# A change to a kernel

A Trainium2 kernel in raw Bass. Each change is traced through the code before it is run; then its result is given, and at the end why.

## The inputs

The reference program's inputs, by name, type and shape:

~~~text
L0_attn_x: float32 [16, 512, 128]
L0_attn_sf_w: float32 [128, 128]
L0_attn_sf_b: float32 [128]
L0_attn_mask: float32 [128, 128]
L0_attn_wq: float32 [128, 128]
L0_attn_bq: float32 [128]
L0_attn_wk: float32 [128, 128]
L0_attn_bk: float32 [128]
L0_attn_wv: float32 [128, 128]
L0_attn_bv: float32 [128]
L0_attn_wo: float32 [128, 128]
L0_attn_bo: float32 [128]
L0_attn_ff1_w: float32 [512, 128]
L0_attn_ff1_b: float32 [512]
L0_attn_ff2_w: float32 [128, 512]
L0_attn_ff2_b: float32 [128]
L0_attn_g1: float32 [128]
L0_attn_b1: float32 [128]
L0_attn_g2: float32 [128]
L0_attn_b2: float32 [128]
L0_attn_g3: float32 [128]
L0_attn_b3: float32 [128]
L0_ffn_wg: float32 [32, 128]
L0_ffn_w1: float32 [32, 128, 128]
L0_ffn_w2: float32 [32, 128, 128]
L0_ffn_w3: float32 [32, 128, 128]
L0_ffn_sw1: float32 [128, 128]
L0_ffn_sw2: float32 [128, 128]
L0_ffn_sw3: float32 [128, 128]
~~~

## The kernel

This version passes the check below. Parts that the changes do not touch are left out, as marked.

~~~python
from contextlib import ExitStack
import concourse.bass as bass
from concourse import mybir
FP32 = mybir.dt.float32
BF16 = mybir.dt.bfloat16
I32 = mybir.dt.int32
U32 = mybir.dt.uint32
ALU = mybir.AluOpType
ACT = mybir.ActivationFunctionType
AX = mybir.AxisListType.X
P = 128
NB, SEQ, D = 16, 512, 128
TILES = SEQ // P
NH, DH = 16, 8
FFC = 4
NE, TOPK, GROUPS, TOPG = 32, 4, 8, 4
GE = NE // GROUPS
NTOK = NB * SEQ
CAP = int(1.25 * NTOK * TOPK / NE)
CT = CAP // P
W_AT, ID_AT = D, D + NE
ROW = D + NE + 1
SLOTS = 20
PARTS_Q = (0, 1, 2, 0, 1, 0)
PARTS_K = (0, 0, 0, 1, 1, 2)
NS = len(PARTS_Q)
LN_EPS, SUM_EPS = 1e-5, 1e-9
PE_AT = {"t1": -18, "sf": -15, "t2": -10, "q": -9, "k": -7, "v": -5, "pv": (3, 5, 6, 5), "by_token": 9, "ct": 27, "wo": 29, "t3": 35, "ff1": (36, 37, 37, 38), "ff2": (41, 41, 42, 42), "t4": 48, "logits": 52, "counts": 67}
ACT_AT = {"n1T": -18, "n2T": -10, "q_out": -9, "k_out": -7, "q_part2": -7, "k_part2": -6, "save": 6, "ctT": 28, "n3T": 35, "h1": (36, 37, 37, 38), "x2T": 48, "exp": 55}
DVE_AT = {"stats0": -23, "aggr0": -22, "norm0": -19, "x1": -15, "stats1": -14, "aggr1": -13, "norm1": -11, "v_out": -3, "den": 9, "rden": 10, "ctx": 11, "xm": 29, "stats2": 31, "aggr2": 32, "norm2": 34, "xf": 42, "stats3": 43, "aggr3": 45, "norm3": 47, "lg": 52, "group_max": 53, "group_top": 54, "group_idx": 55, "ex_sum": 56, "rz": 57, "group_eq": 56, "group_left": 57, "masked": 58, "top": 59, "top_idx": 60, "top_eq": 61, "sel": 64, "pos": 68, "weight_sum": 68, "over": 69, "rws": 70, "chosen": 71, "slots8": 72, "idx": 73}
POOL_AT = {"xsf": -23, "rstd0": -22, "rstd1": -12, "x1b": -8, "xfb": -8, "q_less1": -8, "k_less1": -6, "q_less2": -6, "k_less2": -5, "rstd2": 32, "xs": 31, "rstd3": 46, "exs": 54, "sw": 58, "wm": 67, "row": 71, "scatter": (73, 74, 74, 75, 77, 77, 78, 78, 78, 79, 80, 81, 82, 83, 84, 85)}
FAR = 65536.0
class Batch:
    def __init__(self, r, k, copies=2):
        self.r, self.k, self.copies = r, k, copies
        self.n = copies * r + k
        self.par = k % copies
        self.half = r + k // copies
    def shift(self, by):
        return Batch(self.r, self.k + by, self.copies)
    def live(self):
        return not isinstance(self.n, int) or 0 <= self.n < NB
def after(engine, semaphore, value):
    if isinstance(value, int) and value <= 0:
        return
    engine.wait_ge(semaphore, value)
def due(b, slot, at):
    sequence = b.shift(-(at // SLOTS))
    return sequence if at % SLOTS == slot and sequence.live() else None
def done_before(sequence, at, other):
    count = sequence.n - (other - at) // SLOTS
    return min(count, NB) if isinstance(count, int) else count
def run_sequences(engine, iteration):
    for b in range(-2, 6):
        iteration(Batch(0, b))
    with engine.Fori(3, NB // 2 - 1) as r:
        iteration(Batch(r, 0))
        iteration(Batch(r, 1))
    for b in range(NB - 2, NB + 4):
        iteration(Batch(0, b))
def build(nc, x, sfT, maskT, wqT, wkT, wvT, woT, ff1T, ff2T, sf_b, bq, bk, bv, bo, ff1_b, ff2_b,
# ... lines 62 to 64 left out
    slots = nc.dram_tensor("slots", [NE * CAP, ROW], FP32, kind="Internal").ap()
    slots_v = slots.rearrange("(e c p) r -> e p c r", p=P, c=CT)
    ysum = [nc.dram_tensor(f"ysum{i}", [NTOK + CAP, D], FP32, kind="Internal").ap() for i in range(2)]
    ysum_v = [y[0:NTOK, :].rearrange("(b t p) d -> b p t d", p=P, t=TILES) for y in ysum]
    z = nc.dram_tensor("z", [NTOK, D], FP32, kind="Internal").ap()
    z_v = z.rearrange("(b t p) d -> b p t d", p=P, t=TILES)
    xT = nc.dram_tensor("xT", [NB, D, SEQ], FP32, kind="Internal").ap()
    with ExitStack() as ctx:
        place = ctx
        def sb(name, shape, dt=FP32):
            return place.enter_context(nc.sbuf_tensor(name, shape, dt))
        def pair(name, shape, dt=FP32):
            return [sb(f"{name}_{i}", shape, dt) for i in range(2)]
        def sem(name):
            return ctx.enter_context(nc.semaphore(name))
        SFT, MASKT, SFW = sb("SFT", [P, D]), sb("MASKT", [P, D]), sb("SFW", [P, D])
        WQ, WK, WV, WO = sb("WQ", [P, D]), sb("WK", [P, D]), sb("WV", [P, D]), sb("WO", [P, D])
        FF1, FF2 = sb("FF1", [P, FFC * P]), sb("FF2", [P, FFC, D])
        WG = sb("WG", [P, NE])
        SW1, SW2, SW3 = sb("SW1", [P, D]), sb("SW2", [P, D]), sb("SW3", [P, D])
        SFB, BV, BO, FF2B = sb("SFB", [P, D]), sb("BV", [P, D]), sb("BO", [P, D]), sb("FF2B", [P, D])
        BQ, BK, BQS = sb("BQ", [P, 1]), sb("BK", [P, 1]), sb("BQS", [P, 1])
        G1, B1, G2, B2 = sb("G1", [P, 1]), sb("B1", [P, 1]), sb("G2", [P, 1]), sb("B2", [P, 1])
        G3, B3, FF1B = sb("G3", [P, 1]), sb("B3", [P, 1]), sb("FF1B", [P, FFC])
        IDENT = sb("IDENT", [P, P])
        CAUSAL = sb("CAUSAL", [P, 2 * P])
        EARLIER, ALLONE = sb("EARLIER", [P, P], BF16), sb("ALLONE", [P, P], BF16)
        NEGHALF, EPS, ZERO, STEP = (sb(n, [P, TILES]) for n in ("NEGHALF", "EPS", "ZERO", "STEP"))
        IOTA_I = sb("IOTA_I", [P, NE], I32)
        IOTA_E, SLOT0 = sb("IOTA_E", [P, NE]), sb("SLOT0", [P, NE])
        TOK_I, TOK = sb("TOK_I", [P, CT], I32), sb("TOK", [P, CT])
        FILL = sb("FILL", [P, CT, ROW])
        TICK, HOLD, POOL_HOLD = sb("TICK", [P, 1]), sb("HOLD", [P, 9]), sb("POOL_HOLD", [P, TILES])
        HOLDS = pair("HOLDS", [P, 1])
        seq_scope = ExitStack()
        place = seq_scope
        X, X1B, XFB = pair("X", [P, TILES, D]), pair("X1B", [P, TILES, D]), pair("XFB", [P, TILES, D])
        X1 = sb("X1", [P, TILES, D])
        XM = sb("XM", [P, TILES, D])
        XS = sb("XS", [P, TILES, D])
        NORM_C, NORM_D = sb("NORM_C", [P, TILES, D]), sb("NORM_D", [P, TILES, D])
        NORM = [NORM_C, NORM_C, NORM_D]
        NORMT_C, NORMT_D = sb("NORMT_C", [P, SEQ]), sb("NORMT_D", [P, SEQ])
        NORMT = [NORMT_C, NORMT_C, NORMT_D]
        STATS = [sb(f"STATS{i}", [P, TILES, 6]) for i in range(4)]
        MV = [sb(f"MV{i}", [P, TILES, 2]) for i in range(4)]
        VE = [sb(f"VE{i}", [P, TILES]) for i in range(4)]
        RSTD = [sb(f"RSTD{i}", [P, TILES]) for i in range(4)]
        QF, KF = sb("QF", [P, SEQ]), sb("KF", [P, SEQ])
        QP = [sb(f"QP{i}", [P, SEQ], BF16) for i in range(3)]
        KP = [sb(f"KP{i}", [P, SEQ], BF16) for i in range(3)]
        QS, KS = pair("QS", [P, NH, SEQ], BF16), pair("KS", [P, NH, SEQ], BF16)
        VONE = pair("VONE", [P, TILES, NH, DH + 1])
        ATT = pair("ATT", [P, 5, 2, 512])
        OSB = sb("OSB", [P, SEQ])
        DEN, RDEN = sb("DEN", [P, TILES, 4]), sb("RDEN", [P, TILES, 4])
        CTX, CTXT = sb("CTX", [P, TILES, D]), sb("CTXT", [P, SEQ])
        H1 = sb("H1", [P, FFC, SEQ])
        ROWS = pair("ROWS", [P, TILES, ROW])
        X2T = sb("X2T", [P, SEQ])
        LG, ML = sb("LG", [P, TILES, NE]), sb("ML", [P, TILES, NE])
        GM, GM8 = sb("GM", [P, TILES, GROUPS]), sb("GM8", [P, TILES, 8])
        GI, IX = sb("GI", [P, TILES, 8], U32), sb("IX", [P, TILES, 8], U32)
        RMAX, ZSUM, RZ = sb("RMAX", [P, TILES]), sb("ZSUM", [P, TILES]), sb("RZ", [P, TILES])
        NEG, LEFT = sb("NEG", [P, TILES * GROUPS, TOPG]), sb("LEFT", [P, TILES * GROUPS])
        M8 = sb("M8", [P, TILES, 8])
        EQE = sb("EQE", [P, TILES, NE, TOPK])
        SEL = sb("SEL", [P, TILES + 1, NE], BF16)
        EXS, EX, SW, WM = (sb(n, [P, TILES, NE]) for n in ("EXS", "EX", "SW", "WM"))
        WS, WSE, RWS = sb("WS", [P, TILES]), sb("WSE", [P, TILES]), sb("RWS", [P, TILES])
        POS, PB, OVER, PO, PV = (sb(n, [P, TILES, NE]) for n in ("POS", "PB", "OVER", "PO", "PV"))
        CARRY, TOTAL = sb("CARRY", [P, NE]), sb("TOTAL", [P, NE])
        D8 = sb("D8", [P, TILES, 8])
        IDX = pair("IDX", [P, TILES, TOPK], I32)
        SC = ctx.enter_context(nc.psum_tensor("SC", [P, 4, 512], FP32))
        O = ctx.enter_context(nc.psum_tensor("O", [P, 512], FP32))
        LA = ctx.enter_context(nc.psum_tensor("LA", [P, 512], FP32))
        LB = ctx.enter_context(nc.psum_tensor("LB", [P, 512], FP32))
        LC = ctx.enter_context(nc.psum_tensor("LC", [P, 512], FP32))
        const_in, filled = sem("const_in"), sem("filled")
# ... lines 145 to 149 left out
        tok_next = sem("tok_next")
        setup_pool, setup_dve, setup_act = sem("setup_pool"), sem("setup_dve"), sem("setup_act")
        second_zeroed = sem("second_zeroed")
        dve_slots = sem("dve_slots")
# ... lines 154 to 168 left out
        (x2_ready, t4_done, x2T_ready, logits_done, lg_ready, rmax_ready, exs_ready, ex_ready, rz_ready,
         sw_ready, sel_ready, wm_ready, counts_done, pos_ready, carry_ready, rws_ready, row_ready,
         idx_ready) = (sem(n) for n in (
            "x2_ready", "t4_done", "x2T_ready", "logits_done", "lg_ready", "rmax_ready", "exs_ready", "ex_ready",
            "rz_ready", "sw_ready", "sel_ready", "wm_ready", "counts_done", "pos_ready", "carry_ready",
            "rws_ready", "row_ready", "idx_ready"))
        consts = [(SFT[:, :], sfT), (MASKT[:, :], maskT), (WQ[:, :], wqT), (WK[:, :], wkT), (WV[:, :], wvT),
                  (WO[:, :], woT), (FF1[:, :], ff1T), (FF2[:, :, :], ff2T.rearrange("(c f) d -> f c d", f=P)),
                  (WG[:, :], wgT), (SW1[:, :], sw1), (SW2[:, :], sw2), (SW3[:, :], sw3),
                  (SFB[:, :], sf_b.partition_broadcast(P)), (BV[:, :], bv.partition_broadcast(P)),
                  (BO[:, :], bo.partition_broadcast(P)), (FF2B[:, :], ff2_b.partition_broadcast(P)),
                  (BQ[:, :], bq), (BK[:, :], bk), (G1[:, :], g1), (B1[:, :], b1), (G2[:, :], g2),
                  (B2[:, :], b2), (G3[:, :], g3), (B3[:, :], b3), (FF1B[:, :], ff1_b)]
        CONST_IN = 16 * len(consts)
        SETUP_POOL, SETUP_DVE = 16, 10
        WHOLE = NTOK // CAP
        FILLS = NE + WHOLE + 3
        STACKED = 16 * 2 * NS
        SENT = 16 * TILES * TOPK
        seq_block = seq_scope.enter_context(nc.Block())
        @seq_block.sync
        def _(sp):
            sp.dma_start(X[0][:, :, :], x_v[0]).then_inc(x_in[0], 16)
            for dst, src in consts[0::2]:
                sp.dma_start(dst, src).then_inc(const_in, 16)
            def iteration(b):
                c, e, nxt = b.shift(1), b.shift(-2), b.shift(2)
                if nxt.live() and not (isinstance(nxt.n, int) and nxt.n == 0):
                    after(sp, x_used, nxt.n - 1)
                    sp.dma_start(X[nxt.par][:, :, :], x_v[bass.ds(nxt.n, 1)].rearrange("o p t d -> (o p) t d")
                                 ).then_inc(x_in[nxt.par], 16)
                if e.live():
                    sp.wait_ge(x2_ready, e.n + 1)
                    sp.dma_start(ysum_v[0][bass.ds(e.n, 1)].rearrange("o p t d -> (o p) t d"),
                                 ROWS[e.par][:, :, 0:D]).then_inc(y_stored[e.par], 16)
                    sp.wait_ge(x2T_ready, e.n + 1)
                    sp.dma_start(xT[bass.ds(e.n, 1)].rearrange("o d t -> (o d) t"), X2T[:, :]).then_inc(xT_saved, 16)
                if c.live():
                    after(sp, sc_ready, SLOTS * (c.n - 1))
                    if isinstance(c.n, int) and c.n == 1:
                        sp.wait_ge(second_zeroed, 2)
                    for stack, parts, order, ready in (
                            (QS, QP, PARTS_Q, (q01_ready, q2_ready, q3_ready)),
                            (KS, KP, PARTS_K, (k01_ready, k2_ready, k3_ready))):
                        for part in range(3):
                            sp.wait_ge(ready[part], c.n + 1)
                            for at in range(NS):
                                if order[at] == part:
                                    sp.dma_start(
                                        stack[c.par][DH * at:DH * (at + 1), :, :],
                                        parts[part][:, :].rearrange_multi_partition(
                                            "(d h) t -> d h t", d=DH).to_physical()
                                    ).then_inc(stack_in[c.par], 16)
            run_sequences(sp, iteration)
        @seq_block.gpsimd
        def _(pool):
            nc.gpsimd.memset(IDENT[:, :], 0.0).then_inc(setup_pool, 1)
            nc.gpsimd.memset(CAUSAL[:, :], 1.0).then_inc(setup_pool, 1)
# ... lines 227 to 229 left out
            nc.gpsimd.memset(ZERO[:, :], 0.0).then_inc(setup_pool, 1)
            nc.gpsimd.memset(STEP[:, :], float(SEQ)).then_inc(setup_pool, 1)
            nc.gpsimd.iota(IOTA_I[:, :], pattern=[[1, NE]], base=0, channel_multiplier=0).then_inc(setup_pool, 1)
            nc.gpsimd.iota(TOK_I[:, :], pattern=[[P, CT]], base=0, channel_multiplier=1).then_inc(setup_pool, 1)
# ... lines 234 to 244 left out
            nc.gpsimd.tensor_scalar(SLOT0[:, :], IOTA_E[:, :], float(CAP), 1.0, ALU.mult, ALU.add
                                    ).then_inc(setup_pool, 1)
            nc.gpsimd.memset(KS[0][:, :, :], 0.0).then_inc(setup_pool, 1)
            pool.wait_ge(const_in, CONST_IN)
            last_slot = pool.to_reg(NE * CAP - 1)
            def rstd(i, b):
                pool.wait_ge(aggr_done[i], b.n + 1)
                nc.gpsimd.tensor_tensor(VE[i][:, :], MV[i][:, :, 1], EPS[:, :], ALU.add).then_inc(eps_added[i], 1)
                pool.wait_ge(eps_added[i], b.n + 1)
                nc.gpsimd.tensor_tensor(RSTD[i][:, :], VE[i][:, :], NEGHALF[:, :], ALU.pow
                                        ).then_inc(rstd_ready[i], 1)
            def row_bc(vec):
                return vec[:, :].unsqueeze(1).to_broadcast([P, TILES, D])
            def scatter(f, at):
                tile, k = divmod(at, TOPK)
                if at == 0:
# ... lines 261 to 270 left out
            def iteration(b):
                for s in range(SLOTS):
                    if isinstance(b.n, int) and b.n == -1 and s in (4, 14):
                        nc.gpsimd.memset((QS, KS)[s == 14][1][:, :, :], 0.0).then_inc(second_zeroed, 1)
                    if c := due(b, s, POOL_AT["xsf"]):
                        pool.wait_ge(x_in[c.par], 16 * (c.half + 1))
# ... lines 277 to 331 left out
                    if f := due(b, s, POOL_AT["row"]):
# ... lines 333 to 337 left out
                        nc.gpsimd.tensor_tensor(ROWS[f.par][:, :, ID_AT], TOK[:, 0:TILES], ZERO[:, :], ALU.add
                                                ).then_inc(row_ready, 1)
                    for at in range(TILES * TOPK):
                        if f := due(b, s, POOL_AT["scatter"][at]):
                            scatter(f, at)
            run_sequences(pool, iteration)
        @seq_block.vector
        def _(dve):
            ticks = [0]
            def base(b):
                return (b.n + 2) * SLOTS
            nc.vector.memset(FILL[:, :, :], 0.0).then_inc(setup_dve, 1)
            nc.vector.memset(ALLONE[:, :], 1.0).then_inc(setup_dve, 1)
            nc.vector.memset(SEL[:, :, :], 0.0).then_inc(setup_dve, 1)
            nc.vector.memset(CARRY[:, :], 0.0).then_inc(setup_dve, 1)
            nc.vector.memset(O[:, :], 0.0).then_inc(setup_dve, 1)
            nc.vector.memset(QS[0][:, :, :], 0.0).then_inc(setup_dve, 1)
            dve.wait_ge(setup_pool, SETUP_POOL)
            for i in range(2):
                nc.vector.memset(VONE[i][:, :, :, DH:DH + 1], 1.0).then_inc(setup_dve, 1)
            dve.wait_ge(setup_dve, 1)
            nc.vector.tensor_scalar(FILL[:, :, ID_AT], TOK[:, :], float(NTOK), None, ALU.add).then_inc(setup_dve, 1)
            dve.wait_ge(const_in, CONST_IN)
            nc.vector.tensor_tensor(SFW[:, :], SFT[:, :], MASKT[:, :], ALU.mult).then_inc(setup_dve, 1)
            def hold(place):
                nc.vector.memset(HOLD[:, place:place + 1], 0.0)
            def stats(i, src):
                for t in range(TILES):
                    last = nc.vector.bn_stats(STATS[i][:, t, :], src[:, t, :])
                return last
            def aggregate(i):
                hold(i)
                for t in range(TILES):
                    last = nc.vector.bn_aggr(MV[i][:, t, :], STATS[i][:, t, :])
                last.then_inc(aggr_done[i], 1)
            def normalise(i, dst, src, b):
                dve.wait_ge(rstd_ready[i], b.n + 1)
                for t in range(TILES):
                    last = nc.vector.tensor_scalar(dst[:, t, 0:D], src[:, t, :], MV[i][:, t, 0:1],
                                                   RSTD[i][:, t:t + 1], ALU.subtract, ALU.mult)
                return last
            def tiles(psum):
                return psum[:, :].rearrange("p (t d) -> p t d", t=TILES)
            def mask_group(b, s):
                hg, j = divmod(s, 5)
# ... lines 383 to 398 left out
            def context(b, hg, step):
                lc = LC[:, :].rearrange("p (t h r) -> p t h r", t=TILES, h=4)
                if step == 0:
                    dve.wait_ge(ot_done, 4 * b.n + hg + 1)
                    return nc.vector.tensor_scalar(DEN[:, :, :], lc[:, :, :, DH], SUM_EPS, None, ALU.add)
                if step == 1:
                    return nc.vector.reciprocal(RDEN[:, :, :], DEN[:, :, :])
                dst = CTX[:, :, 4 * DH * hg:4 * DH * (hg + 1)].rearrange("p t (h c) -> p t h c", h=4)
                if hg == 0:
                    after(dve, ct_done, b.n)
                nc.vector.tensor_tensor(dst, lc[:, :, :, 0:DH],
                                        RDEN[:, :, :].unsqueeze(3).to_broadcast([P, TILES, 4, DH]),
                                        ALU.mult).then_inc(ctx_ready, 1)
                return None
            def iteration(b):
                for s in range(SLOTS):
# ... lines 415 to 437 left out
                    if c := due(b, s, DVE_AT["v_out"]):
                        dve.wait_ge(v_done, c.n + 1)
                        after(dve, pv_done, 4 * (c.n - 1))
                        nc.vector.tensor_tensor(
                            VONE[c.par][:, :, :, 0:DH], LA[:, :].rearrange("p (t h c) -> p t h c", t=TILES, h=NH),
                            BV[:, :].rearrange("p (h c) -> p h c", h=NH).unsqueeze(1).to_broadcast(
                                [P, TILES, NH, DH]), ALU.add).then_inc(v_ready, 1)
                        last = None
                    for step, name in enumerate(("den", "rden", "ctx")):
# ... lines 447 to 576 left out
        def _(act):
            def rows_of(y, first, last):
                return y[first:last, :].rearrange("(c p) d -> p c d", p=P)
            fills = [(slots_v[i], FILL[:, :, :]) for i in range(NE)]
            fills += [(rows_of(ysum[1], i * CAP, (i + 1) * CAP), FILL[:, :, 0:D]) for i in range(WHOLE)]
            fills += [(rows_of(ysum[1], WHOLE * CAP, NTOK), FILL[:, 0:(NTOK - WHOLE * CAP) // P, 0:D])]
            fills += [(rows_of(y, NTOK, NTOK + CAP), FILL[:, :, 0:D]) for y in ysum]
            assert len(fills) == FILLS
            for dst, src in consts[1::2]:
                act.dma_start(dst, src).then_inc(const_in, 16)
            act.wait_ge(setup_dve, SETUP_DVE - 1)
            act.wait_ge(const_in, CONST_IN)
            nc.scalar.mul(BQS[:, :], BQ[:, :], DH ** -0.5).then_inc(setup_act, 1)
            def relu_group(b, s):
                hg, j = divmod(s, 5)
                act.wait_ge(relu_dve, SLOTS * b.n + s + 1)
                if j == 0:
                    after(act, pv_done, 4 * b.n + hg - 1)
                src = SC[:, 2 * (s % 2):2 * (s % 2) + 2, :]
                dst = ATT[hg % 2][:, j, :, :]
                if j < 4:
                    lo = P if j < 2 else 2 * P
                    src, dst = src[:, :, lo:512], dst[:, :, lo:512]
                else:
                    src = src.rearrange("p a (h q) -> p (a h) q", h=2)[:, :, P:2 * P]
                    dst = dst.rearrange("p a (h q) -> p (a h) q", h=2)[:, :, P:2 * P]
                nc.scalar.activation(dst, src, ACT.Relu).then_inc(relu_act, 1)
            def save_context(b, hg):
                act.wait_ge(pv_done, 4 * b.n + hg + 1)
                after(act, ot_done, 4 * b.n + hg)
                nc.scalar.copy(OSB[:, :], O[:, :]).then_inc(o_saved, 1)
            def iteration(b):
                for s in range(SLOTS):
                    if isinstance(b.n, int) and 2 <= s < 13 and 0 <= 11 * b.n + s - 2 < FILLS:
                        dst, src = fills[11 * b.n + s - 2]
                        act.dma_start(dst, src).then_inc(filled, 16)
                    if b.live():
                        relu_group(b, s)
# ... lines 615 to 617 left out
                    if c := due(b, s, ACT_AT["n1T"]):
                        act.wait_ge(t1_done, c.n + 1)
                        after(act, v_done, c.n)
                        nc.scalar.activation(NORMT[0][:, :], LA[:, :], ACT.Identity, bias=B1[:, :],
                                             scale=G1[:, :]).then_inc(n1T_ready, 1)
                    if c := due(b, s, ACT_AT["n2T"]):
                        act.wait_ge(t2_done, c.n + 1)
                        act.wait_ge(sf_done, c.n + 1)
                        nc.scalar.activation(NORMT[1][:, :], LA[:, :], ACT.Identity, bias=B2[:, :],
                                             scale=G2[:, :]).then_inc(n2T_ready, 1)
                    if c := due(b, s, ACT_AT["q_out"]):
                        act.wait_ge(q_done, c.n + 1)
# ... lines 630 to 635 left out
                        nc.scalar.activation(QP[0][:, :], LA[:, :], ACT.Identity, bias=BQS[:, :],
                                             scale=DH ** -0.5).then_inc(q01_ready, 1)
                    if c := due(b, s, ACT_AT["k_out"]):
                        act.wait_ge(k_done, c.n + 1)
# ... lines 640 to 676 left out
        def _(pe):
            pe.wait_ge(setup_dve, SETUP_DVE)
            pe.wait_ge(setup_pool, SETUP_POOL)
            pe.wait_ge(const_in, CONST_IN)
            LA_USERS = {"t1": (n1T_ready, 1, 1), "logits": (lg_ready, 1, 1), "sf": (x1_ready, 1, 1),
                        "t2": (n2T_ready, 1, 1), "q": (q01_ready, 1, 1), "k": (k01_ready, 1, 1),
                        "v": (v_ready, 1, 1), "counts": (pos_ready, 1, 1)}
            LB_USERS = {"ct": (ctT_ready, 1, 1), "wo": (xm_ready, 1, 1),
                        "t3": (n3T_ready, 1, 1), "ff2": (xf_ready, 1, 1)}
            LC_USERS = {"t4": (x2T_ready, 1, 1)}
# ... lines 687 to 689 left out
            def start_of(user):
                if user.startswith("by_token"):
                    return PE_AT["by_token"] + 5 * int(user[-1])
                at = PE_AT[user.split("_")[0]]
                return at[int(user[-1]) if user.startswith("ff1") else 0] if isinstance(at, tuple) else at
            def bank_read(users, user, sequence):
                start = start_of(user)
                others = sorted((name for name in users if name != user),
                                key=lambda name: (start - start_of(name)) % SLOTS)
                for name in others[:1] if not isinstance(sequence.n, int) else others:
                    semaphore, counts, which = users[name]
                    count = done_before(sequence, start, start_of(name))
                    if not isinstance(count, int) or count > 0:
                        pe.wait_ge(semaphore, counts * (count - 1) + which)
            def transposes(psum, src):
                for t in range(TILES):
                    last = nc.tensor.transpose(psum[:, t * P:(t + 1) * P], src(t), IDENT[:, :])
                return last
            def by_token(psum, srcT, weight, width):
                for t in range(TILES):
                    last = nc.tensor.matmul(psum[:, t * width:(t + 1) * width], srcT[:, t * P:(t + 1) * P],
                                            weight, start=True, stop=True)
                return last
            def scores(b, s):
                hg, j = divmod(s, 5)
                if s == 0:
                    pe.wait_ge(stack_in[b.par], STACKED * (b.half + 1))
                after(pe, relu_act, SLOTS * b.n + s - 1)
                q, k = QS[b.par], KS[b.par]
                bank = 2 * (s % 2)
                def block(head, at, col, key):
                    return nc.tensor.matmul(SC[:, at, col:col + SEQ - key * P], k[:, head, key * P:(key + 1) * P],
                                            q[:, head, key * P:SEQ], start=True, stop=True)
                for i in range(2):
                    head = 4 * hg + 2 * (j % 2) + i
                    if j < 2:
                        last = block(head, bank + i, 0, 0)
                    elif j < 4:
                        block(head, bank + i, 0, 3)
                        last = block(head, bank + i, P, 1)
                    else:
                        block(4 * hg + 2 * i, bank + i, 0, 2)
                        last = block(4 * hg + 2 * i + 1, bank + i, 2 * P, 2)
                last.then_inc(sc_ready, 1)
            def context(b, hg, key):
                pe.wait_ge(relu_act, SLOTS * b.n + 5 * hg + (2, 4, 5, 4)[key])
                if key == 0:
                    pe.wait_ge(v_ready, b.n + 1)
                    after(pe, o_saved, 4 * b.n + hg)
                a = ATT[hg % 2]
                for i in range(4):
                    if key == 0:
                        att = a[:, i // 2, i % 2, :]
                    elif key == 1:
                        att = a[:, 2 + i // 2, i % 2, P:512]
                    elif key == 2:
                        att = a[:, 4, i // 2, 2 * P * (i % 2):2 * P * (i % 2 + 1)]
                    else:
                        att = a[:, 2 + i // 2, i % 2, 0:P]
                    last = nc.tensor.matmul(O[32 * i:32 * i + DH + 1, key * P:SEQ], VONE[b.par][:, key, 4 * hg + i, :],
                                            att, start=key == 0, stop=key == 2)
                if key == 2:
                    last.then_inc(pv_done, 1)
            def context_by_token(b, hg):
                pe.wait_ge(o_saved, 4 * b.n + hg + 1)
                bank_read(LC_USERS, f"by_token_{hg}", b)
                transposes(LC, lambda t: OSB[:, t * P:(t + 1) * P]).then_inc(ot_done, 1)
            def iteration(b):
                for s in range(SLOTS):
                    if b.live():
                        scores(b, s)
                    for key in (0, 1, 3, 2):
                        for hg in range(4):
                            if q := due(b, s, PE_AT["pv"][key] + 5 * hg):
                                context(q, hg, key)
                    for hg in range(4):
                        if q := due(b, s, PE_AT["by_token"] + 5 * hg):
# ... lines 767 to 788 left out
                    if c := due(b, s, PE_AT["v"]):
                        bank_read(LA_USERS, "v", c)
                        by_token(LA, NORMT[1], WV[:, :], D).then_inc(v_done, 1)
                    if d := due(b, s, PE_AT["ct"]):
                        pe.wait_ge(ctx_ready, 4 * (d.n + 1))
# ... lines 794 to 803 left out
                    for i in range(FFC):
                        if d := due(b, s, PE_AT["ff1"][i]):
# ... lines 806 to 808 left out
                            nc.tensor.matmul((LB, LC)[i % 2][:, :], FF1[:, i * P:(i + 1) * P], NORMT[2][:, :],
                                             start=True, stop=True).then_inc(ff1_done, 1)
                    for t in range(TILES):
                        if d := due(b, s, PE_AT["ff2"][t]):
# ... lines 813 to 844 left out
        LIST = pair("LIST", [P, CT, ROW])
        WCOL = pair("WCOL", [P, CT])
        IDS = pair("IDS", [P, CT], I32)
        XE, SH, HT = pair("XE", [P, SEQ]), pair("SH", [P, SEQ]), pair("HT", [P, SEQ])
        XSH = sb("XSH", [P, SEQ])
        OUTB, ZB = pair("OUTB", [P, CT, D]), sb("ZB", [P, TILES, D])
# ... lines 851 to 856 left out
        PAIRS = NE // 2
        SHARED = 2
        CHUNKS = [(0, 0, 4), (0, 4, 4), (0, 8, 2), (SHARED, 0, 2), (1, 0, 4), (1, 4, 4), (1, 8, 2), (SHARED, 2, 2)]
        NCH = len(CHUNKS)
        OWN = [k for k, ch in enumerate(CHUNKS) if ch[0] != SHARED]
        LISTED, ADDED = 16 * 5, 16 * CT
        T_BANK, H1_BANK = [SC[:, 0, :], SC[:, 1, :]], [SC[:, 2, :], SC[:, 3, :]]
        H3_BANK, OUT_BANK = [LA[:, :], LB[:, :]], [LC[:, :], O[:, :]]
        block = experts_scope.enter_context(nc.Block())
        def run_pairs(engine, pair_of):
            pair_of(0, True, False)
            with engine.Fori(1, PAIRS - 1) as p:
                pair_of(p, False, False)
            pair_of(PAIRS - 1, False, True)
        @block.sync
        def _(sp):
            for i in range(2):
                sp.wait_ge(rows_sent[i], SENT * NB // 2)
                sp.wait_ge(y_stored[i], 16 * NB // 2)
            sp.wait_ge(xT_saved, 16 * NB)
            def store_z(p):
                sp.wait_ge(out_saved, (p + 1) * NCH)
                sp.dma_start(z_v[bass.ds(p, 1)].rearrange("o p t d -> (o p) t d"), ZB[:, :, :]).then_inc(z_stored, 16)
            def pair_of(p, first, last):
                for q in range(2):
                    e = p * 2 + q
                    after(sp, out_saved, (p - 1) * NCH + 4 * q + 3)
                    sp.dma_start(LIST[q][:, :, :], slots_v[bass.ds(e, 1)].rearrange("o p c r -> (o p) c r")
                                 ).then_inc(list_in[q], 16)
                    sp.dma_start(WCOL[q][:, :].unsqueeze(2),
                                 slots_v[bass.ds(e, 1), :, :, bass.ds(e + W_AT, 1)].rearrange(
                                     "o p c r -> (o p) c r"), allow_slow_non_contiguous=True).then_inc(list_in[q], 16)
                    for dst, src in ((W1, w1), (W3, w3), (W2, w2)):
                        sp.dma_start(dst[q][:, :], src[bass.ds(e, 1)].rearrange("o i j -> (o i) j")
                                     ).then_inc(list_in[q], 16)
                if not first:
                    store_z(p - 1)
                sp.dma_start(XSH[:, :], xT[bass.ds(p, 1)].rearrange("o d t -> (o d) t")).then_inc(xsh_in, 16)
                if last:
                    store_z(p)
            run_pairs(sp, pair_of)
        @block.gpsimd
        def _(pool):
            def pair_of(p, first, last):
                for q in range(2):
                    pool.wait_ge(ids_ready, p * 2 + q + 1)
                    if not first:
                        pool.wait_ge(added[q], p * ADDED)
                    for k, (who, tile0, n) in enumerate(CHUNKS):
                        if who != q:
                            continue
                        if k % 4 < 2:
                            pool.wait_ge(out_saved, p * NCH + k + 1 + k % 4)
                            after(pool, held, p * 4 + q * 2 + k % 4)
                            nc.gpsimd.tensor_tensor(POOL_HOLD[:, :], ZERO[:, :], ZERO[:, :], ALU.add).then_inc(held, 1)
                        for tile in range(tile0, tile0 + n):
                            pool.indirect_dma_start(
                                out=ysum[q][:, :],
                                out_offset=bass.IndirectOffsetOnAxis(ap=IDS[q][:, tile:tile + 1], axis=0),
                                in_=OUTB[q][:, tile, :], in_offset=None, compute_op=ALU.add,
                            ).then_inc(added[q], 16)
            run_pairs(pool, pair_of)
        @block.scalar
        def _(act):
            def evacuate(p, j):
                act.wait_ge(tr_done, p * len(OWN) + j + 1)
                n = CHUNKS[OWN[j]][2] * P
                back = (p * NCH + OWN[j - 2] + 1) if j >= 2 else (p - 1) * NCH + OWN[j - 2] + 1
                after(act, h_done, back)
                nc.scalar.copy(XE[j % 2][:, 0:n], T_BANK[j % 2][:, 0:n]).then_inc(xe_ready, 1)
            def pair_of(p, first, last):
                if first:
                    evacuate(p, 0)
                for k, (who, tile0, n) in enumerate(CHUNKS):
                    nxt = (k + 1) % NCH
                    if nxt in OWN and not (last and nxt == 0):
                        evacuate(p + (nxt == 0), OWN.index(nxt))
                    act.wait_ge(h_done, p * NCH + k + 1)
                    after(act, ht_ready, p * NCH + k - 1)
                    nc.scalar.activation(SH[k % 2][:, 0:n * P], H1_BANK[k % 2][:, 0:n * P], ACT.Silu
                                         ).then_inc(silu_done, 1)
            run_pairs(act, pair_of)
        @block.vector
        def _(dve):
            def save(p, k):
                who, tile0, n = CHUNKS[k]
                dve.wait_ge(ffn_done, p * NCH + k + 1)
                src = OUT_BANK[k % 2][:, 0:n * P].rearrange("p (t d) -> p t d", d=D)
                if who == SHARED:
                    if tile0 == 0:
                        after(dve, z_stored, p * 16)
                    nc.vector.tensor_copy(ZB[:, tile0:tile0 + n, :], src).then_inc(out_saved, 1)
                else:
                    if tile0 == 0:
                        after(dve, added[who], p * ADDED)
                    nc.vector.tensor_tensor(
                        OUTB[who][:, tile0:tile0 + n, :], src,
                        WCOL[who][:, tile0:tile0 + n].unsqueeze(2).to_broadcast([P, n, D]), ALU.mult
                    ).then_inc(out_saved, 1)
            def pair_of(p, first, last):
                for k, (who, tile0, n) in enumerate(CHUNKS):
                    if who != SHARED and tile0 == 0:
                        dve.wait_ge(list_in[who], (p + 1) * LISTED)
                        after(dve, added[who], p * ADDED)
                        nc.vector.tensor_copy(IDS[who][:, :], LIST[who][:, :, ID_AT]).then_inc(ids_ready, 1)
                    dve.wait_ge(silu_done, p * NCH + k + 1)
                    after(dve, ffn_done, p * NCH + k - 1)
                    nc.vector.tensor_tensor(HT[k % 2][:, 0:n * P], SH[k % 2][:, 0:n * P],
                                            H3_BANK[k % 2][:, 0:n * P], ALU.mult).then_inc(ht_ready, 1)
                    if k > 0:
                        save(p, k - 1)
                    elif not first:
                        save(p - 1, NCH - 1)
                if last:
                    save(p, NCH - 1)
            run_pairs(dve, pair_of)
        @block.tensor
        def _(pe):
            def transpose(p, j):
                who, tile0, n = CHUNKS[OWN[j]]
                if tile0 == 0:
                    pe.wait_ge(list_in[who], (p + 1) * LISTED)
                after(pe, xe_ready, p * len(OWN) + j - 1)
                for t in range(n):
                    last = nc.tensor.transpose(T_BANK[j % 2][:, t * P:(t + 1) * P], LIST[who][:, tile0 + t, 0:D],
                                               IDENT[:, :])
                last.then_inc(tr_done, 1)
            def up(p, k):
                who, tile0, n = CHUNKS[k]
                if who == SHARED:
                    pe.wait_ge(xsh_in, (p + 1) * 16)
                    moving, first_w, third_w = XSH[:, tile0 * P:(tile0 + n) * P], SW1, SW3
                else:
                    j = OWN.index(k)
                    pe.wait_ge(xe_ready, p * len(OWN) + j + 1)
                    moving, first_w, third_w = XE[j % 2][:, 0:n * P], W1[who], W3[who]
                after(pe, ht_ready, p * NCH + k - 1)
                nc.tensor.matmul(H1_BANK[k % 2][:, 0:n * P], first_w[:, :], moving, start=True, stop=True)
                nc.tensor.matmul(H3_BANK[k % 2][:, 0:n * P], third_w[:, :], moving, start=True, stop=True
                                 ).then_inc(h_done, 1)
            def down(p, k):
                who, tile0, n = CHUNKS[k]
                pe.wait_ge(ht_ready, p * NCH + k + 1)
                after(pe, out_saved, p * NCH + k - 1)
                for t in range(n):
                    last = nc.tensor.matmul(OUT_BANK[k % 2][:, t * P:(t + 1) * P], HT[k % 2][:, t * P:(t + 1) * P],
                                            (SW2 if who == SHARED else W2[who])[:, :], start=True, stop=True)
                last.then_inc(ffn_done, 1)
            def pair_of(p, first, last):
                if first:
                    transpose(p, 0)
                for k in range(NCH):
                    nxt = (k + 1) % NCH
                    if nxt in OWN and not (last and nxt == 0):
                        transpose(p + (nxt == 0), OWN.index(nxt))
                    up(p, k)
                    if k > 0:
                        down(p, k - 1)
                    elif not first:
                        down(p - 1, NCH - 1)
                if last:
                    down(p, NCH - 1)
            run_pairs(pe, pair_of)
# ... lines 1020 to 1022 left out
        DEPTH = 8
        Y0, Y1, Z, RES = ([sb(f"{name}_{i}", [P, TILES, D]) for i in range(DEPTH)] for name in ("Y0", "Y1", "Z", "RES"))
        FSTATS, FMV = ([sb(f"{name}_{i}", [P, TILES, width]) for i in range(DEPTH)]
                       for name, width in (("FSTATS", 6), ("FMV", 2)))
        FVE, FRSTD = ([sb(f"{name}_{i}", [P, TILES]) for i in range(DEPTH)] for name in ("FVE", "FRSTD"))
# ... lines 1028 to 1031 left out
        block = final_scope.enter_context(nc.Block())
        def run_last(engine, step, lag):
            for b in range(DEPTH):
                step(Batch(0, b, DEPTH))
            with engine.Fori(1, NB // DEPTH) as r:
                for k in range(DEPTH):
                    step(Batch(r, k, DEPTH))
            for b in range(NB, NB + lag):
                step(Batch(0, b, DEPTH))
        @block.sync
        def _(sp):
            for q in range(2):
                sp.wait_ge(added[q], ADDED * PAIRS)
            sp.wait_ge(z_stored, 16 * PAIRS)
            def load(b):
                after(sp, res_ready, b.n - DEPTH + 1)
                for dst, src in ((Y0, ysum_v[0]), (Y1, ysum_v[1]), (Z, z_v)):
                    sp.dma_start(dst[b.par][:, :, :], src[bass.ds(b.n, 1)].rearrange("o p t d -> (o p) t d")
                                 ).then_inc(y_in[b.par], 16)
            run_last(sp, load, 0)
        @block.gpsimd
        def _(pool):
            def step(b):
                if b.live():
                    pool.wait_ge(part_ready, b.n + 1)
                    nc.gpsimd.tensor_tensor(Y0[b.par][:, :, :], Y0[b.par][:, :, :], Z[b.par][:, :, :], ALU.add
                                            ).then_inc(sum_ready, 1)
                a = b.shift(-2)
                if a.live():
                    pool.wait_ge(faggr_done, a.n + 1)
                    nc.gpsimd.tensor_tensor(FVE[a.par][:, :], FMV[a.par][:, :, 1], EPS[:, :], ALU.add
                                            ).then_inc(feps_added, 1)
                    pool.wait_ge(feps_added, a.n + 1)
                    nc.gpsimd.tensor_tensor(FRSTD[a.par][:, :], FVE[a.par][:, :], NEGHALF[:, :], ALU.pow
                                            ).then_inc(frstd_ready, 1)
            run_last(pool, step, 2)
        @block.vector
        def _(dve):
            def step(b):
                if b.live():
                    dve.wait_ge(y_in[b.par], 48 * (b.half + 1))
                    nc.vector.tensor_tensor(Y0[b.par][:, :, :], Y0[b.par][:, :, :], Y1[b.par][:, :, :], ALU.add
                                            ).then_inc(part_ready, 1)
                a = b.shift(-1)
                if a.live():
                    dve.wait_ge(sum_ready, a.n + 1)
                    for t in range(TILES):
                        last = nc.vector.bn_stats(FSTATS[a.par][:, t, :], Y0[a.par][:, t, :])
                    last.then_inc(fstats_done, 1)
                a = b.shift(-3)
                if a.live():
                    dve.wait_ge(frstd_ready, a.n + 1)
                    after(dve, out_stored[a.par], 16 * a.half)
                    for t in range(TILES):
                        last = nc.vector.tensor_scalar(RES[a.par][:, t, :], Y0[a.par][:, t, :], FMV[a.par][:, t, 0:1],
                                                       FRSTD[a.par][:, t:t + 1], ALU.subtract, ALU.mult)
                    last.then_inc(res_ready, 1)
                a = b.shift(-1)
                if a.live():
                    dve.wait_ge(fstats_done, a.n + 1)
                    after(dve, res_ready, a.n - DEPTH + 1)
                    nc.vector.memset(HOLDS[a.k % 2][:, :], 0.0)
                    for t in range(TILES):
                        last = nc.vector.bn_aggr(FMV[a.par][:, t, :], FSTATS[a.par][:, t, :])
                    last.then_inc(faggr_done, 1)
            run_last(dve, step, 3)
        @block.scalar
        def _(act):
            def store(b):
                act.wait_ge(res_ready, b.n + 1)
                act.dma_start(out_v[bass.ds(b.n, 1)].rearrange("o p t d -> (o p) t d"), RES[b.par][:, :, :]
                              ).then_inc(out_stored[b.par], 16)
            run_last(act, store, 0)
            for stored in out_stored:
                act.wait_ge(stored, 16 * NB // DEPTH)
        final_scope.close()
_INS = ["x", "sfT", "maskT", "wqT", "wkT", "wvT", "woT", "ff1T", "ff2T", "sf_b", "bq", "bk", "bv", "bo", "ff1_b",
        "ff2_b", "g1", "b1", "g2", "b2", "g3", "b3", "wgT", "w1", "w2", "w3", "sw1", "sw2", "sw3"]
def kernel(**inputs):
# ... lines 1111 to 1116 left out
    def by_width(w):
        w = _np.asarray(w)
        return w.reshape(NH, DH, -1).transpose(1, 0, 2).reshape(w.shape[0], -1)
    def col(v):
        return _np.asarray(v).reshape(-1, 1)
    laid = {"x": a["x"], "sfT": a["sf_w"].T, "maskT": a["mask"].T, "wqT": by_width(a["wq"]).T,
# ... lines 1123 to 1130 left out
    for name in _INS:
        v = _np.ascontiguousarray(laid[name])
        arrays[f"in_{name}_dram"] = v
        args.append(nc.dram_tensor(f"in_{name}_dram", v.shape, _mybir.dt.from_np(v.dtype), kind="ExternalInput").ap())
    args.append(nc.dram_tensor("out_0_dram", (NB, SEQ, D), _mybir.dt.float32, kind="ExternalOutput").ap())
# ... lines 1136 to 1139 left out
~~~

## The check

Each version is built for the chip and then run in the instruction-level simulator with its race detector on. The run must end, and the outputs must be finite and agree with the reference within bounds. A version can fail by a data race, a semaphore race, a deadlock, NaN or inf, wrong values, a read of memory that it has not written, or a refusal by the build. The simulator fills memory that was never written with NaN and refuses most reads of bytes that still belong to an earlier tile.

## Change 1, to the kernel above

~~~diff
--- before.py
+++ after.py
@@ -24,6 +24,7 @@
 PARTS_Q = (0, 1, 2, 0, 1, 0)
 PARTS_K = (0, 0, 0, 1, 1, 2)
 NS = len(PARTS_Q)
+SIDES, NH2, DEPTH_S = 2, NH // 2, 8
 LN_EPS, SUM_EPS = 1e-5, 1e-9
 PE_AT = {"t1": -18, "sf": -15, "t2": -10, "q": -9, "k": -7, "v": -5, "pv": (3, 5, 6, 5), "by_token": 9, "ct": 27, "wo": 29, "t3": 35, "ff1": (36, 37, 37, 38), "ff2": (41, 41, 42, 42), "t4": 48, "logits": 52, "counts": 67}
 ACT_AT = {"n1T": -18, "n2T": -10, "q_out": -9, "k_out": -7, "q_part2": -7, "k_part2": -6, "save": 6, "ctT": 28, "n3T": 35, "h1": (36, 37, 37, 38), "x2T": 48, "exp": 55}
@@ -113,7 +114,7 @@
         QF, KF = sb("QF", [P, SEQ]), sb("KF", [P, SEQ])
         QP = [sb(f"QP{i}", [P, SEQ], BF16) for i in range(3)]
         KP = [sb(f"KP{i}", [P, SEQ], BF16) for i in range(3)]
-        QS, KS = pair("QS", [P, NH, SEQ], BF16), pair("KS", [P, NH, SEQ], BF16)
+        QS, KS = pair("QS", [P, NH2, SEQ], BF16), pair("KS", [P, NH2, SEQ], BF16)
         VONE = pair("VONE", [P, TILES, NH, DH + 1])
         ATT = pair("ATT", [P, 5, 2, 512])
         OSB = sb("OSB", [P, SEQ])
@@ -172,15 +173,17 @@
             "x2_ready", "t4_done", "x2T_ready", "logits_done", "lg_ready", "rmax_ready", "exs_ready", "ex_ready",
             "rz_ready", "sw_ready", "sel_ready", "wm_ready", "counts_done", "pos_ready", "carry_ready",
             "rws_ready", "row_ready", "idx_ready"))
-        consts = [(SFT[:, :], sfT), (MASKT[:, :], maskT), (WQ[:, :], wqT), (WK[:, :], wkT), (WV[:, :], wvT),
+        consts = [(SFT[:, :], sfT), (MASKT[:, :], maskT), (H1[:, 0, 0:D], wqT), (H1[:, 1, 0:D], wkT), (WV[:, :], wvT),
                   (WO[:, :], woT), (FF1[:, :], ff1T), (FF2[:, :, :], ff2T.rearrange("(c f) d -> f c d", f=P)),
                   (WG[:, :], wgT), (SW1[:, :], sw1), (SW2[:, :], sw2), (SW3[:, :], sw3),
                   (SFB[:, :], sf_b.partition_broadcast(P)), (BV[:, :], bv.partition_broadcast(P)),
                   (BO[:, :], bo.partition_broadcast(P)), (FF2B[:, :], ff2_b.partition_broadcast(P)),
-                  (BQ[:, :], bq), (BK[:, :], bk), (G1[:, :], g1), (B1[:, :], b1), (G2[:, :], g2),
+                  *[(bias[SIDES * 32 * i:SIDES * 32 * (i + 1), :], col.rearrange(
+                      "(d h i) o -> i d h o", d=DH, i=SIDES)[i]) for bias, col in ((BQ, bq), (BK, bk))
+                    for i in range(SIDES)], (G1[:, :], g1), (B1[:, :], b1), (G2[:, :], g2),
                   (B2[:, :], b2), (G3[:, :], g3), (B3[:, :], b3), (FF1B[:, :], ff1_b)]
         CONST_IN = 16 * len(consts)
-        SETUP_POOL, SETUP_DVE = 16, 10
+        SETUP_POOL, SETUP_DVE = 16, 12
         WHOLE = NTOK // CAP
         FILLS = NE + WHOLE + 3
         STACKED = 16 * 2 * NS
@@ -215,9 +218,9 @@
                             for at in range(NS):
                                 if order[at] == part:
                                     sp.dma_start(
-                                        stack[c.par][DH * at:DH * (at + 1), :, :],
+                                        stack[c.par][at:P:DEPTH_S, :, :],
                                         parts[part][:, :].rearrange_multi_partition(
-                                            "(d h) t -> d h t", d=DH).to_physical()
+                                            "(g h) t -> g h t", g=SIDES * DH).to_physical()
                                     ).then_inc(stack_in[c.par], 16)
             run_sequences(sp, iteration)
         @seq_block.gpsimd
@@ -359,6 +362,10 @@
             nc.vector.tensor_scalar(FILL[:, :, ID_AT], TOK[:, :], float(NTOK), None, ALU.add).then_inc(setup_dve, 1)
             dve.wait_ge(const_in, CONST_IN)
             nc.vector.tensor_tensor(SFW[:, :], SFT[:, :], MASKT[:, :], ALU.mult).then_inc(setup_dve, 1)
+            for i, weight in enumerate((WQ, WK)):
+                nc.vector.tensor_copy(weight[:, :].rearrange("p (i d h) -> p i d h", i=SIDES, d=DH),
+                                      H1[:, i, 0:D].rearrange("p (d h i) -> p i d h", d=DH, i=SIDES)
+                                      ).then_inc(setup_dve, 1)
             def hold(place):
                 nc.vector.memset(HOLD[:, place:place + 1], 0.0)
             def stats(i, src):
@@ -584,7 +591,7 @@
             assert len(fills) == FILLS
             for dst, src in consts[1::2]:
                 act.dma_start(dst, src).then_inc(const_in, 16)
-            act.wait_ge(setup_dve, SETUP_DVE - 1)
+            act.wait_ge(setup_dve, SETUP_DVE - 3)
             act.wait_ge(const_in, CONST_IN)
             nc.scalar.mul(BQS[:, :], BQ[:, :], DH ** -0.5).then_inc(setup_act, 1)
             def relu_group(b, s):
@@ -718,18 +725,25 @@
                 q, k = QS[b.par], KS[b.par]
                 bank = 2 * (s % 2)
                 def block(head, at, col, key):
-                    return nc.tensor.matmul(SC[:, at, col:col + SEQ - key * P], k[:, head, key * P:(key + 1) * P],
-                                            q[:, head, key * P:SEQ], start=True, stop=True)
-                for i in range(2):
-                    head = 4 * hg + 2 * (j % 2) + i
-                    if j < 2:
-                        last = block(head, bank + i, 0, 0)
-                    elif j < 4:
-                        block(head, bank + i, 0, 3)
-                        last = block(head, bank + i, P, 1)
-                    else:
-                        block(4 * hg + 2 * i, bank + i, 0, 2)
-                        last = block(4 * hg + 2 * i + 1, bank + i, 2 * P, 2)
+                    side = P // SIDES * (head % SIDES)
+                    rows = slice(side, side + P // SIDES)
+                    return nc.tensor.matmul(SC[:, at, col:col + SEQ - key * P],
+                                            k[rows, head // SIDES, key * P:(key + 1) * P],
+                                            q[rows, head // SIDES, key * P:SEQ], start=True, stop=True)
+                head = 4 * hg + 2 * (j % 2)
+                if j < 2:
+                    block(head, bank, 0, 0)
+                    last = block(head + 1, bank + 1, 0, 0)
+                elif j < 4:
+                    block(head, bank, 0, 3)
+                    block(head + 1, bank + 1, 0, 3)
+                    block(head, bank, P, 1)
+                    last = block(head + 1, bank + 1, P, 1)
+                else:
+                    block(4 * hg, bank, 0, 2)
+                    block(4 * hg + 3, bank + 1, 2 * P, 2)
+                    block(4 * hg + 2, bank + 1, 0, 2)
+                    last = block(4 * hg + 1, bank, 2 * P, 2)
                 last.then_inc(sc_ready, 1)
             def context(b, hg, key):
                 pe.wait_ge(relu_act, SLOTS * b.n + 5 * hg + (2, 4, 5, 4)[key])
~~~

### Trace

1. The hunks, in order.
   - Constants `SIDES, NH2, DEPTH_S = 2, 8, 8` are added.
   - `QS`/`KS` shrink to `[P, 8, SEQ]` BF16.
   - `consts` stages wqT/wkT in `H1[:, 0, 0:D]` and `H1[:, 1, 0:D]`, and splits BQ/BK into two DMAs each. `SETUP_DVE` goes from 10 to 12.
   - The stack DMAs write `stack[c.par][at:P:DEPTH_S, :, :]` from `"(g h) t -> g h t"`, g=16.
   - DVE gains two copies from H1 into WQ/WK, each incrementing `setup_dve`.
   - ACT waits for `SETUP_DVE - 3`.
   - `scores` contracts 64 rows per head, with a new order of matmuls into the SC banks.

2. Are the widths permuted consistently? `by_width` gives columns (d, head), head 0..15. The copy reads `"p (d h i)"` with d=8, i=2, so head = 2h+i, and writes column 64i + 8d + h. Q therefore leaves the PE with partition 64i + 8d + h. With g = 8i + d, the DMA reads partition 8g + h and writes partition 8g + at, free index h. Head 5 has i=1, h=2: the matmul takes `rows` 64..127 and `head // SIDES` = 2. Both agree, for q and k alike.

3. Which stack rows are not written by DMA? `at` runs 0..5, so 8g+6 and 8g+7 receive nothing. For at=5 the slice is 5, 13, ..., 125: 16 partitions, in bounds. The spare rows come from the full-tile memsets `KS[0][:, :, :]`, `QS[0][:, :, :]` and `(QS, KS)[s == 14][1][:, :, :]`. SP waits for `second_zeroed` 2 before the copy-1 stack. PE waits for both setup counts. No NaN arises there.

4. Is the DMA legal? The destination steps partitions only in dim 0. The source steps partitions in h too, but goes through `.to_physical()`. The Trainium skill's DMA page warns against an SBUF-side pattern whose later dims step partitions; here the source is expressed as a physical pattern of [8 rows,16], [1 row,8], [1,512]. What the builder makes of it is not printed. Destination shape [16, 8, 512] equals source shape. Twelve DMAs per sequence give 192 = `STACKED`.

5. Setup counts. DVE increments: six memsets, two VONE, FILL's id column (9), SFW (10), the two copies (12). PE waits for 12 before its first matmul, so WQ/WK are complete. ACT needs 9 for FILL; `SETUP_DVE - 3` = 9. Constants: 25 entries lose BQ and BK and gain four, making 27. `CONST_IN` follows `len(consts)` and both strides 0::2 and 1::2 are issued. The counts close.

6. Can H1's staging be overwritten early? The FF1 result reaches H1 only after `ff1_done`, which PE issues after `pe.wait_ge(setup_dve, SETUP_DVE)`. Both DVE reads have completed by then. The DVE reads follow `dve.wait_ge(const_in, CONST_IN)`. The staging is ordered.

7. Bias DMAs. Destination `bias[64*i:64*(i+1), :]` is [64, 1]; the source after `[i]` is [8, 8, 1] with d step 16 and h step 2. Both have 64 elements, and d and h merge into one run of step 2, so value d*8+h lands at partition 64i+8d+h, matching the Q layout if the column is in (d head) order, whose line is left out. The shapes differ in rank, unlike the other printed DMAs, which match. Whether the builder demands equal shapes is not shown; this remains a possible refusal and is not a finding.

8. DVE copies: FP32 SBUF to SBUF, partition plus three free dims, both operands starting at partition 0. Output and input each cover 128 elements. Legal.

9. The scores operands. k rows 0..63 or 64..127 start at 0 or 64, an allowed row-tile start. Each matmul has K=64 and M=128, so it occupies half of the array rows and writes all four PSUM quadrants. Side 0 and side 1 are now different row tiles, with no row group shared. Formerly K=128 made all of them use the full array.

10. Banks for j<2: even head side 0 into `bank`, odd head side 1 into `bank + 1`. Different banks. For j=2,3: (side 0, bank), (side 1, bank+1), (side 0, bank), (side 1, bank+1). Each bank receives one side only. No conflict.

11. Banks for j=4, hg=0, s=4: bank = 2*(4%2) = 0.
    - `block(4 * hg, bank, 0, 2)`: head 0, side 0, bank 0, columns 0..255.
    - `block(4 * hg + 3, bank + 1, 2 * P, 2)`: head 3, side 1, bank 1, columns 256..511.
    - `block(4 * hg + 2, bank + 1, 0, 2)`: head 2, side 0, bank 1, columns 0..255.
    - `last = block(4 * hg + 1, bank, 2 * P, 2)`: head 1, side 1, bank 0, columns 256..511.
    
    Is the third ordered after the second? They use disjoint row groups and the same bank across all quadrants. No wait stands between them. The tensor engine page of the Trainium skill lets matmuls of different row tiles run concurrently, with starts about 4 ns apart, while starts and ends keep program order. The head 2 matmul can begin on row groups 0-1 when head 0 has streamed its 256 columns, at which point head 3's slightly later stream is still writing bank 1.

12. Is that overlap permitted? The PSUM page of the Trainium skill says different row tiles may not access one bank at the same time, that software must synchronise them, and that disjoint columns do not help: `PSUM_COLLISION` or wrong sums. Queue order gives ordered completion but does not exclude overlap. The first and fourth have the same relation in bank 0, though further apart. So j=4 holds an unordered pair of row-tile writes. It recurs at s = 4, 9, 14, 19 for every sequence.

13. Do neighbouring steps add more? `after(pe, relu_act, SLOTS * b.n + s - 1)` leaves the previous step's matmuls in the other two banks. Middle step s=9 uses banks 2 and 3, s=8 used 0 and 1. At s=19 (bank 2) the next sequence's s=0 uses bank 0. Other users are K=128 and cannot overlap a half-array tile. `last.then_inc(sc_ready, 1)` covers the earlier three by in-order completion, so relu reads and restacking stay ordered.

14. Weighing. Layout, zero rows, setup counts and staging all close. Two doubts remain: the bias DMA's shape mismatch, which rests on unseen builder behaviour, and the j=4 group, where two row tiles write one bank with nothing between them. The latter follows from the printed lines and is met in the first sequence. The forecast is a PSUM bank conflict reported as a race, with some room for a detector that takes queue order on TensorE as enough.

Verdict before the run: it fails with a data race (chance of passing: 38 in 100).

### Result

The version was refused by the build.

~~~text
ValueError: Your last dimension for in_bq_dram ap.ap=[[2, 64]] isn't contiguous! This results in O(n) DMAs for 1 element each. Fix or silence with `dma_start(..., allow_slow_non_contiguous=True)` or `with nc.allow_non_contiguous_dma(reason=...)`, which add [1, 1] padding
  line 1150, in kernel: build(nc, *args)
  line 192, in build: @seq_block.sync
  line 196, in _: sp.dma_start(dst, src).then_inc(const_in, 16)
~~~

## Trying a fix

The message refuses `sp.dma_start(dst, src)` in the loop over `consts[0::2]`: the access pattern of `in_bq_dram` is `[[2, 64]]`, whose last dimension steps 2 elements. The rearrange `"(d h i) o -> i d h o"` followed by `[i]` gives steps 16, 2 and 1 with counts 8, 8 and 1. Since 8 * 2 = 16, these merge into 64 elements of step 2, one element per descriptor. The split of `(BQ, bq), (BK, bk)` set it off; `bk` has the same slip. One repair is to put value 16d + 2h + i at partition 64i + 8d + h from a contiguous source. Reordering both columns where `kernel` fills the input arrays supplies this without silencing the guard, beside the host reordering already done by `by_width`. The plain loads of BQ and BK can then return.

~~~diff
--- before.py
+++ after.py
@@ -179,7 +179,5 @@
                   (SFB[:, :], sf_b.partition_broadcast(P)), (BV[:, :], bv.partition_broadcast(P)),
                   (BO[:, :], bo.partition_broadcast(P)), (FF2B[:, :], ff2_b.partition_broadcast(P)),
-                  *[(bias[SIDES * 32 * i:SIDES * 32 * (i + 1), :], col.rearrange(
-                      "(d h i) o -> i d h o", d=DH, i=SIDES)[i]) for bias, col in ((BQ, bq), (BK, bk))
-                    for i in range(SIDES)], (G1[:, :], g1), (B1[:, :], b1), (G2[:, :], g2),
+                  (BQ[:, :], bq), (BK[:, :], bk), (G1[:, :], g1), (B1[:, :], b1), (G2[:, :], g2),
                   (B2[:, :], b2), (G3[:, :], g3), (B3[:, :], b3), (FF1B[:, :], ff1_b)]
         CONST_IN = 16 * len(consts)
@@ -1145,4 +1143,6 @@
     for name in _INS:
         v = _np.ascontiguousarray(laid[name])
+        if name in ("bq", "bk"):
+            v = _np.ascontiguousarray(v.reshape(DH, NH2, SIDES).transpose(2, 0, 1).reshape(P, 1))
         arrays[f"in_{name}_dram"] = v
         args.append(nc.dram_tensor(f"in_{name}_dram", v.shape, _mybir.dt.from_np(v.dtype), kind="ExternalInput").ap())
~~~

Both bias sources become whole contiguous columns with destinations of equal shape, and `CONST_IN` follows the list back to 25 entries. The new order rests on `bq` and `bk` arriving in (d head) order, which the earlier kernel's direct loads imply. The refusal may have hidden a fault in the physical stack pattern or the two row tiles sharing a bank at j=4. Those remain the main doubts, with passing somewhat likelier than not. Chance of passing: 62 in 100.

The patched version failed with a data race.

~~~text
PsumBankConflict: PSUM bank conflict (core 0): PE WRITE(SC) and the earlier PE WRITE(SC) both use PSUM bank 1, partitions 0-31, and nothing orders them: the earlier instruction is PE instruction #40 and engine PE is only synchronized with PE instructions through #26. PSUM collision: two Tensor Engine matmuls from different row tiles (stationary operands at SBUF partitions 64 and 0, tiling mode 64x128) write the same PSUM bank quadrant (partitions 0-127 and 0-127) without ordering. The PE array runs different row tiles of one tiling mode concurrently; on trn2 this is NRT error 1004 (PSUM_COLLISION) at 4 or more fp32 columns per matmul and silently wrong sums at 1-2 columns. Order the two with a semaphore wait, or put them on different banks. (neuron-cc's scheduler fences such pairs, in a pass concourse does not run; Tile serializes the accesses to each PSUM bank.)
[cut]
~~~

### A second try, on top of the first

The first fault is gone: the bias loads build, and a second fault that the refusal hid now shows. Step 11 found it. The message names PE writes to `SC` in bank 1 from row tiles at partitions 64 and 0. At j=4, `block(4 * hg + 3, bank + 1, 2 * P, 2)` reads side 1, then `block(4 * hg + 2, bank + 1, 0, 2)` reads side 0, with no wait between them. Bank 0 has the same slip with heads 0 and 1. The message is cut after its advice. One repair is to give each bank one side. Placing head i in bank i % 2 and column half i // 2 does so without a wait, as at j below 4. The reader of slot 4 of `ATT` in `context` must follow that placement.

~~~diff
--- before.py
+++ after.py
@@ -740,7 +740,7 @@
                 else:
                     block(4 * hg, bank, 0, 2)
-                    block(4 * hg + 3, bank + 1, 2 * P, 2)
-                    block(4 * hg + 2, bank + 1, 0, 2)
-                    last = block(4 * hg + 1, bank, 2 * P, 2)
+                    block(4 * hg + 1, bank + 1, 0, 2)
+                    block(4 * hg + 2, bank, 2 * P, 2)
+                    last = block(4 * hg + 3, bank + 1, 2 * P, 2)
                 last.then_inc(sc_ready, 1)
             def context(b, hg, key):
@@ -756,5 +756,5 @@
                         att = a[:, 2 + i // 2, i % 2, P:512]
                     elif key == 2:
-                        att = a[:, 4, i // 2, 2 * P * (i % 2):2 * P * (i % 2 + 1)]
+                        att = a[:, 4, i % 2, 2 * P * (i // 2):2 * P * (i // 2 + 1)]
                     else:
                         att = a[:, 2 + i // 2, i % 2, 0:P]
~~~

Every `scores` step now writes side 0 only into `bank` and side 1 only into `bank + 1`, and a bank pair is reused only after the relu of two steps before. `relu_group` treats both banks and both 256-column halves alike, so swapping two quarters leaves it right; the left-out body of `mask_group` is likely symmetric too. The remaining risk is a wrong value from the stack layout or the bias order, or a later conflict. Passing is likely. Chance of passing: 84 in 100.

The patched version passed the check.

The passing run confirms the last patch: in `scores` each SC bank now takes one row tile, and `context` reads the moved heads. It cures the fault and adds no wait, though the patched version was not run on a chip. The bias order now comes from the host, so the split of BQ and BK by their DMAs is given up. Both forecasts guessed at left-out lines, the bias column's order and `mask_group`; the values agreed with the reference.

## Why change 1 failed

Two rules decide the case. In raw Bass, the builder's message refuses a DMA operand whose last dimension, after merging, has a step above 1, unless the call or an enclosing `nc.allow_non_contiguous_dma` allows it. Before the change both bias columns were read whole, at step 1. The Trainium skill's PSUM page rules that different row tiles must not write one bank and quadrant at the same time. Before, every scores matmul used all 128 rows, so there was one row tile.

On a chip. The build refuses this version, so no program exists and nothing reaches a chip.

The trace in hindsight. Step 7 went wrong. It derived "one run of step 2" and 64 elements, exactly the refused pattern, then asked only whether the ranks of source and destination match. Whether a step of 2 in the last dimension is accepted was never asked. The printed code held the clue: the `WCOL` load, which picks one column out of each row, carries `allow_slow_non_contiguous=True`, while `sp.dma_start(dst, src)` and `act.dma_start(dst, src)` over `consts` do not. The Trainium skill's DMA page, in its rule on a strided last dimension, points to the same place.

Steps 11 and 12 found the second fault. The build stopped before any simulation of it, and once the bias loads were accepted the run reported it. The weighing in step 14 put a simulated race ahead of a refusal that comes earlier.

To carry over. When a rearrange splits or reorders a DRAM operand of a DMA, write out its merged steps and check that the last one is 1, or that the call carries `allow_slow_non_contiguous=True` or stands under `nc.allow_non_contiguous_dma`, before looking at anything the simulator would find.
